# A change to a kernel

A Trainium2 kernel in raw Bass. Each change is traced through the code before it is run; then its result is given, and at the end why.

## The inputs

From the reference program:

~~~python
kernel_name = 'mk_lm_tower_d1_tok_ids768_r4_c03f96'
~~~

The reference program's inputs, by name, type and shape:

~~~text
x: int32 [8, 256]
mask_BS_f1_0: float32 [8, 256]
L0_tok_W3: float32 [64, 5, 3]
L0_tok_W5: float32 [64, 5, 5]
L0_tok_W7: float32 [64, 5, 7]
L0_tok_ln_gamma: float32 [192]
L0_tok_ln_beta: float32 [192]
L0_attn_Wq: float32 [192, 256]
L0_attn_Wk: float32 [192, 256]
L0_attn_Wv: float32 [192, 256]
L0_attn_Wo: float32 [256, 192]
L0_attn_Wg: float32 [192, 192]
L0_ffn_router_w: float32 [192, 8]
L0_ffn_w_gate: float32 [8, 192, 192]
L0_ffn_w_up: float32 [8, 192, 192]
L0_ffn_w_down: float32 [8, 192, 192]
L0_ffn_ws_gate: float32 [192, 768]
L0_ffn_ws_up: float32 [192, 768]
L0_ffn_ws_down: float32 [768, 192]
L0_ffn_sg_w: float32 [192, 1]
L0_ffn_sg_b: float32 [1]
~~~

## The kernel

This version passes the check below. Parts that the changes do not touch are left out, as marked.

~~~python
from contextlib import ExitStack
import concourse.bass as bass
import numpy as np
from concourse import mybir
F32 = mybir.dt.float32
F32R = mybir.dt.float32r
I32 = mybir.dt.int32
U32 = mybir.dt.uint32
ALU = mybir.AluOpType
AX = mybir.AxisListType
ACT = mybir.ActivationFunctionType
AX = mybir.AxisListType
P = 128
B, S, D = 8, 256, 192
TILES = B * S // P
GROUPS = 4
GT = TILES // GROUPS
GN = GT * P
D1 = D - P
HEADS, HD = 4, 64
TAPS, CLS = 7, 5
WIN = TAPS * CLS
EXPERTS, HID = 8, 192
SLOTS = 2 * TILES + EXPERTS - 1
LANES = 3
ROUNDS = SLOTS // LANES
SHARED = 768
HTILES = SHARED // P
CHUNK = 2 * HID
CHUNKS = EXPERTS + 2 * SHARED // CHUNK
ROUTER = 32
WIN_LO = 64
UROWS = WIN_LO + WIN
def pieces(xt, blocks, cols, tok):
    for a, b in ((0, 0), (0, 1), (1, 0), (2, 2), (2, 3)):
        yield xt[:, a, tok], blocks[:, b, cols]
def tower(nc, windows, classes, conv_w, tok_mask, gamma, beta, w_qk, w_vg, w_o, ident_in, w_gu, w_dn, w_sdn,
          w_router, gate_bias, counting, out):
    ctx = ExitStack()
    with ctx:
        def sb(name, shape, dt=F32):
            return ctx.enter_context(nc.sbuf_tensor(name, shape, dt))
        def sem(name):
            return ctx.enter_context(nc.semaphore(name))
        sorted_x = nc.dram_tensor("sorted_x", [SLOTS * P, D], F32, kind="Internal").ap()
        sorted_y = nc.dram_tensor("sorted_y", [SLOTS * P, D], F32, kind="Internal").ap()
        bank = [ctx.enter_context(nc.psum_tensor(f"bank{i}", [P, 512], F32)) for i in range(8)]
        h = sb("h", [P, TILES, D])
        ident = sb("ident", [P, P])
# ... lines 50 to 54 left out
        mean3 = sb("mean3", [P, TILES])
        rstd3 = sb("rstd3", [P, TILES])
        half_neg = sb("half_neg", [P, GT])
        zero = sb("zero", [P, D])
        wgu = sb("wgu", [P, 4, CHUNKS * CHUNK], F32R)
        stage = sb("stage", [P, LANES, 2, CHUNK])
        count = sb("count", [P, P + TILES + EXPERTS + SLOTS])
        below, steps = count[:, 0:P], count[:, P:P + TILES]
        desc, slot_no = count[:, P + TILES:P + TILES + EXPERTS], count[:, P + TILES + EXPERTS:]
        ones = sb("ones", [P, P])
        raw_r = sb("raw_r", [P, 2, ROUTER])
        wr = sb("wr", [P, 4, ROUTER], F32R)
# ... lines 67 to 73 left out
        def sa(name, shape, dt=F32):
            return early.enter_context(nc.sbuf_tensor(name, shape, dt))
# ... lines 76 to 100 left out
        recB = sa("recB", [P, GT, HEADS, HD])
        oT = sa("oT", [P, 2, GN])
        early.close()
        x3 = sb("x3", [P, TILES, D])
        x3t = sb("x3t", [P, 3, B * S], F32R)
        hid = sb("hid", [P, HTILES, GN])
        sg = sb("sg", [P, 2, GN])
        wdn = sb("wdn", [P, EXPERTS, 2, D])
        wsdn = sb("wsdn", [P, HTILES, D])
# ... lines 110 to 115 left out
        one = sb("one", [P, TILES, 1])
        alpha = sb("alpha", [P, 2, TILES])
        taken = sb("taken", [P, TILES, EXPERTS])
        run = sb("run", [P, 2, EXPERTS + TILES, EXPERTS])
# ... lines 120 to 123 left out
        expert = sb("expert", [1, SLOTS], I32)
        pos_f = sb("pos_f", [P, 2, TILES])
        pos = sb("pos", [P, 2, TILES], I32)
        xs = sb("xs", [P, 2, LANES, D])
        xst = sb("xst", [P, 3, LANES * P], F32R)
        sgs = sb("sgs", [P, LANES, HID])
        hs = sb("hs", [P, LANES, HID])
        hsT = sb("hsT", [P, 2, LANES * P])
        ys = sb("ys", [P, LANES, D])
        back = [x3, wgu[:, 0, 0:TILES * D].bitcast(F32).rearrange("p (t d) -> p t d", d=D)]
        s_win0 = sem("s_win0")
        s_win = sem("s_win")
        s_small = sem("s_small")
# ... lines 137 to 177 left out
        s_zx = sem("s_zx")
        s_wst = [sem(f"s_wst{j}") for j in range(LANES)]
        s_ghi = sem("s_ghi")
        s_glo = sem("s_glo")
        s_cst = sem("s_cst")
        s_wr = sem("s_wr")
        s_wdn = sem("s_wdn")
        s_x3 = sem("s_x3")
        s_T3 = sem("s_T3")
        s_hi3 = sem("s_hi3")
# ... lines 188 to 196 left out
        s_cnt = sem("s_cnt")
        s_pos = sem("s_pos")
        s_eid = sem("s_eid")
        s_scat = sem("s_scat")
        s_sgu = sem("s_sgu")
        s_sg = sem("s_sg")
        s_hid = sem("s_hid")
# ... lines 204 to 206 left out
        s_xT = sem("s_xT")
# ... lines 208 to 213 left out
        s_hTc = sem("s_hTc")
        s_dn = sem("s_dn")
        s_ys = sem("s_ys")
        s_st = [sem(f"s_st{j}") for j in range(LANES)]
        s_back = [sem(f"s_back{t}") for t in range(TILES)]
        s_sum = sem("s_sum")
        s_out = sem("s_out")
        def wait(eng, s, value):
            if not isinstance(value, int) or value > 0:
                eng.wait_ge(s, value)
        def wait_apart(eng, s, value):
            eng.wait_ge(s, value)
            eng.sem_inc(s_passed, 1)
        def down_bank(j):
            return bank[4][:, 0:D] if j == 2 else bank[7][:, j * D:(j + 1) * D]
        def gate_of(g, t):
            return gt[:, bass.ds(g % 2, 1), t, :]
        def tile_of(x, g, t):
            return x[:, bass.ds(g * GT + t, 1)]
        block = ctx.enter_context(nc.Block())
        @block.sync
        def _(sp):
            sp.dma_start(cls[:, :], classes).then_inc(s_small, 16)
            sp.dma_start(ids[:, 0, :], windows[:, 0:GN]).then_inc(s_win0, 16)
            sp.dma_start(raw_qk, w_qk).then_inc(s_aw, 16)
            sp.dma_start(raw_vg, w_vg).then_inc(s_aw, 16)
            sp.dma_start(wo[:, :, :], w_o).then_inc(s_idn, 16)
            sp.dma_start(ids[:, 1, :], windows[:, GN:2 * GN]).then_inc(s_win, 16)
            sp.dma_start(count[:, :], counting).then_inc(s_cst, 16)
            sp.dma_start(raw_r[:, :, :], w_router).then_inc(s_cst, 16)
            sp.dma_start(gb[:, :], gate_bias).then_inc(s_cst, 16)
            sp.wait_ge(s_const, 1)
            sp.dma_start(sorted_x.rearrange("(s p) d -> p s d", p=P),
                         zero[:, :].unsqueeze(1).to_broadcast([P, SLOTS, D])).then_inc(s_zx, 16)
            sp.wait_ge(s_wlo, 2)
            for g in range(GROUPS):
                if g in (1, 2):
                    sp.wait_ge(s_oh, g)
                    sp.wait_ge(s_win, 16 * g)
                    sp.dma_start(ids[:, (g + 1) % 2, :], windows[:, (g + 1) * GN:(g + 2) * GN]).then_inc(s_win, 16)
                for j in range(LANES):
                    if g:
                        sp.wait_ge(s_glo, LANES * (g - 1) + j + 1)
                    sp.dma_start(stage[:, j, :, :], w_gu[:, LANES * g + j, :, :]).then_inc(s_wst[j], 16)
            sp.wait_ge(s_pv, 8 * GROUPS)
            sp.dma_start(wsdn[:, :, :], w_sdn).then_inc(s_wdn, 16)
            sp.dma_start(wdn[:, :, :, :], w_dn).then_inc(s_wdn, 16)
            def load(i, odd):
                for j in range(LANES):
                    sp.dma_start(xs[:, odd, j, :], sorted_x[bass.ds((i * LANES + j) * P, P), :]
                                 ).then_inc(s_xl[odd * LANES + j], 16)
            def store(i):
                for j in range(LANES):
                    sp.wait_ge(s_ys, LANES * i + j + 1)
                    sp.dma_start(sorted_y[bass.ds((i * LANES + j) * P, P), :], ys[:, j, :]).then_inc(s_st[j], 16)
            sp.wait_ge(s_scat, 16 * 2 * TILES)
            load(0, 0)
            load(1, 1)
            sp.wait_ge(s_xT, 1)
            load(2, 0)
            with sp.Fori(0, (ROUNDS - 3) // 2) as n:
                for k in range(2):
                    sp.wait_ge(s_xT, 2 * n + k + 2)
                    load(2 * n + k + 3, 1 - k)
                    store(2 * n + k)
            for i in range(ROUNDS - 3, ROUNDS):
                store(i)
            for t in range(TILES):
                sp.wait_ge(s_sum, 2 * t + 2)
                sp.wait_ge(s_shr, t + 1)
                sp.dma_start(out[:, t * D:(t + 1) * D], h[:, t, :]).then_inc(s_out, 16)
            sp.wait_ge(s_out, 16 * TILES)
        @block.gpsimd
        def _(pool):
            pool.memset(zero[:, :], 0.0).then_inc(s_const, 1)
            pool.memset(half_neg[:, :], -0.5).then_inc(s_const, 1)
            pool.memset(qz[:, :, :], 0.0).then_inc(s_const, 1)
            def rsqrt(k, g):
                pool.wait_ge(s_ve[k], g + 1)
                out = rstd[:, k, :] if k < 2 else rstd3[:, bass.ds(g * GT, GT)]
                var = var_eps[:, k, :] if k < 2 else var_eps3[:, bass.ds(g * GT, GT)]
                pool.tensor_tensor(out, var, half_neg[:, :], ALU.pow).then_inc(s_rs[k], 1)
            def affine(g, n):
                wait_apart(pool, s_ev, 8 * g + n + 1)
                diag = sT[:, n % 4, :].rearrange("p (b q) -> p b q", q=P)[:, 0::2, :]
                pool.affine_select(out=diag, in_=diag, compare_op=ALU.is_ge, fill=0.0, base=0,
                                   pattern=[[0, 2], [1, P]], channel_multiplier=-1).then_inc(s_mask, 1)
            def low_chunk(g, j):
                pool.wait_ge(s_ghi, LANES * g + j + 1)
                at = bass.ds((LANES * g + j) * CHUNK, CHUNK)
                pool.tensor_tensor(wgu[:, 1::2, at], stage[:, j, :, :], wgu[:, 0::2, at].bitcast(F32),
                                   ALU.subtract).then_inc(s_glo, 1)
            def attention(g, before, more):
                if before:
                    for j in range(LANES):
                        low_chunk(g - 1, j)
                if more:
                    rsqrt(0, g + 1)
                for n in range(8):
                    affine(g, n)
                    if n == 3 and more:
                        rsqrt(1, g + 1)
                    if n == 4 and not more:
                        rsqrt(2, g - 1)
                if before and more:
                    rsqrt(2, g - 1)
            pool.wait_ge(s_const, 2)
            rsqrt(0, 0)
            pool.memset(vp[:, :, :, :], 1.0).then_inc(s_const, 1)
            pool.memset(ones[:, :], 1.0).then_inc(s_const, 1)
            pool.wait_ge(s_whi, 2)
            pool.tensor_tensor(wvg[:, 1::2, :], raw_vg, wvg[:, 0::2, :].bitcast(F32), ALU.subtract).then_inc(s_wlo, 1)
            rsqrt(1, 0)
            attention(0, False, True)
# ... lines 328 to 332 left out
            rsqrt(2, GROUPS - 1)
            pool.wait_ge(s_zx, 16)
            pool.wait_ge(s_pos, 1)
            for t in range(TILES):
                for k in range(2):
                    pool.indirect_dma_start(out=sorted_x, out_offset=bass.IndirectOffsetOnAxis(
                        ap=pos[:, k, t:t + 1].bitcast(U32), axis=0), in_=x3[:, t, :], in_offset=None,
                        bounds_check=SLOTS * P - 1, oob_is_err=True).then_inc(s_scat, 16)
            for j in range(LANES):
                pool.wait_ge(s_st[j], 16 * ROUNDS)
            for t in range(TILES):
                for k in range(2):
                    pool.indirect_dma_start(out=back[k][:, t, :], out_offset=None, in_=sorted_y,
                                            in_offset=bass.IndirectOffsetOnAxis(
                        ap=pos[:, k, t:t + 1].bitcast(U32), axis=0),
                        bounds_check=SLOTS * P - 1, oob_is_err=True).then_inc(s_back[t], 16)
        @block.scalar
        def _(act):
            act.dma_start(cw[:, :], conv_w).then_inc(s_small, 16)
# ... lines 352 to 355 left out
            def embed(g):
                for t in range(GT):
                    if t % 2 == 0:
                        act.wait_ge(s_conv, 2 * g + t // 2 + 1)
                    act.activation(emb[:, t, :], bank[t // 2][:, (t % 2) * D:(t % 2 + 1) * D], ACT.Copy,
                                   scale=msk[:, bass.ds(g * GT + t, 1)]).then_inc(s_emb, 1)
            def high(g):
                act.wait_ge(s_T, g + 1)
                act.activation(xt[:, 0, :], bank[0][:, :], ACT.Copy).then_inc(s_hi, 1)
                act.activation(xt[0:D1, 2, :], bank[1][0:D1, :], ACT.Copy).then_inc(s_hi, 1)
# ... lines 366 to 381 left out
            def high3(g):
                act.wait_ge(s_T3, g + 1)
                tok = slice(g * GN, (g + 1) * GN)
                act.activation(x3t[:, 0, tok], bank[0][:, :], ACT.Copy).then_inc(s_hi3, 1)
                act.activation(x3t[0:D1, 2, tok], bank[1][0:D1, :], ACT.Copy).then_inc(s_hi3, 1)
# ... lines 387 to 403 left out
            def numerators(g, hd):
                act.wait_ge(s_pv, 8 * g + 2 * hd + 2)
                act.activation(numden[:, hd, :], bank[6 + hd % 2][:, :], ACT.Copy).then_inc(s_nd, 1)
            def high_chunk(g, j):
                act.wait_ge(s_wst[j], 16 * g + 16)
                act.activation(wgu[:, 0::2, bass.ds((LANES * g + j) * CHUNK, CHUNK)], stage[:, j, :, :],
                               ACT.Copy).then_inc(s_ghi, 1)
            def attention(g, more):
                feature_parts(g)
                if more:
                    embed(g + 1)
                values_gates(g)
                heads(g, more)
# ... lines 417 to 432 left out
            def logits(g):
                act.wait_ge(s_lgT, g + 1)
                if g >= 2:
                    act.wait_ge(s_lg, g - 1)
                act.activation(lgT[:, g % 2, :], bank[6][0:ROUTER, :], ACT.Copy).then_inc(s_lgc, 1)
            def shared(g, first, behind):
                for m in range(first, behind):
                    act.wait_ge(s_sgu, HTILES * g + m + 1)
                    wait(act, s_hid, HTILES * g + m - 1)
                    act.activation(sg[:, m % 2, :], bank[2 + 2 * (m % 2)][:, :], ACT.Silu).then_inc(s_sg, 1)
# ... lines 443 to 451 left out
            act.activation(one[:, :, 0], lg[:, :, EXPERTS], ACT.Tanh, bias=half_gb[:, 0:1], scale=0.5).then_inc(s_exp, 1)
            shared(0, 4, HTILES)
            shared(1, 0, HTILES)
            shared(2, 0, 2)
            def high_rows(i):
                act.wait_ge(s_xT, i + 1)
                act.activation(xst[:, 0, :], bank[0][:, 0:LANES * P], ACT.Copy).then_inc(s_xhi, 1)
                act.activation(xst[0:D1, 2, :], bank[1][0:D1, 0:LANES * P], ACT.Copy).then_inc(s_xhi, 1)
            def gate(i, j):
                act.wait_ge(s_gu, LANES * i + j + 1)
                act.activation(sgs[:, j, :], bank[2 + j][:, 0:HID], ACT.Silu).then_inc(s_si, 1)
            def results(i):
                for j in range(LANES):
                    act.wait_ge(s_dn, LANES * i + (2, 2, 3)[j])
                    if not isinstance(i, int) or i:
                        act.wait_ge(s_st[j], 16 * i)
                    act.activation(ys[:, j, :], down_bank(j), ACT.Copy).then_inc(s_ys, 1)
            def round_(i, before, more):
                gate(i, 0)
                gate(i, 1)
                gate(i, 2)
                if more:
                    high_rows(i + 1)
                if before:
                    results(i - 1)
                act.wait_ge(s_hT, i + 1)
                act.activation(hsT[:, 0, :], bank[5][:, 0:LANES * P], ACT.Copy).then_inc(s_hTc, 1)
                act.activation(hsT[0:HID - P, 1, :], bank[6][0:HID - P, 0:LANES * P], ACT.Copy).then_inc(s_hTc, 1)
# ... lines 480 to 482 left out
                round_(i, True, True)
            round_(ROUNDS - 1, True, False)
            results(ROUNDS - 1)
            shared(2, 2, HTILES)
            shared(3, 0, HTILES)
        @block.vector
        def _(dve):
            def make_onehot(g):
                dve.tensor_scalar(onehot[:, :], ids[:, bass.ds(g % 2, 1), :].rearrange("p a n -> p (a n)"), cls[0:UROWS, 0:1], None,
                                  ALU.is_equal).then_inc(s_oh, 1)
            def statistics(k, g, src, eps):
                for t in range(GT):
                    dve.bn_stats(stat[:, k, t, :], src(t)).then_inc(s_bn[k], 1)
                wait_apart(dve, s_bn[k], g * GT + GT)
                for t in range(GT):
                    dve.bn_aggr(mv[:, k, t, :], stat[:, k, t, :]).then_inc(s_mv[k], 1)
                dve.wait_ge(s_mv[k], g * GT + GT)
                dve.tensor_scalar(var_eps[:, k, :] if k < 2 else var_eps3[:, bass.ds(g * GT, GT)], mv[:, k, :, 1], eps, None, ALU.add).then_inc(s_ve[k], 1)
                if k == 2:
                    dve.tensor_copy(mean3[:, bass.ds(g * GT, GT)], mv[:, k, :, 0]).then_inc(s_mean, 1)
            def embedding_norm(g, n):
                dve.wait_ge(s_rs[0], g + 1)
                for t in range(GT):
                    dve.scalar_tensor_tensor(out=emb[:, t, :], in0=emb[:, t, :], scalar=mv[:, 0, t, 0:1],
                                             in1=gam[:, :], op0=ALU.subtract, op1=ALU.mult).then_inc(s_gam, 1)
                for t in range(GT):
                    dve.wait_ge(s_gam, GT * g + t + 1)
                    dve.scalar_tensor_tensor(out=tile_of(h, g, t)[:, 0, :], in0=emb[:, t, :],
                                             scalar=rstd[:, 0, t:t + 1],
                                             in1=bet[:, :], op0=ALU.mult, op1=ALU.add).then_inc(s_h0, 1)
                wait_apart(dve, s_h0, GT * g + GT)
# ... lines 514 to 548 left out
            def residual(g):
                for t in range(GT):
                    dve.wait_ge(s_wo, 2 * g + t // 2 + 1)
                    b = bank[2 + t // 2]
                    gg = gate_of(g, t)[:, 0, :]
                    dve.scalar_tensor_tensor(out=gg, in0=gg, scalar=1.0,
                                             in1=b[:, (t % 2) * D:(t % 2 + 1) * D], op0=ALU.add,
                                             op1=ALU.mult).then_inc(s_wog, 1)
                for t in range(GT):
                    hh = tile_of(h, g, t)
                    dve.wait_ge(s_wog, 4 * g + t + 1)
                    dve.scalar_tensor_tensor(out=hh, in0=gate_of(g, t), scalar=0.5, in1=hh, op0=ALU.mult,
                                             op1=ALU.add).then_inc(s_res, 1)
            def normed3(g):
                dve.wait_ge(s_mean, g + 1)
                dve.wait_ge(s_rs[2], g + 1)
                for t in range(GT * g, GT * g + GT):
                    dve.tensor_scalar(x3[:, t, :], h[:, t, :], mean3[:, t:t + 1], rstd3[:, t:t + 1], ALU.subtract,
                                      ALU.mult).then_inc(s_x3, 1)
            def low3(g):
                dve.wait_ge(s_hi3, 2 * g + 2)
                tok = slice(g * GN, (g + 1) * GN)
                dve.tensor_tensor(x3t[:, 1, tok], bank[0][:, :], x3t[:, 0, tok].bitcast(F32),
                                  ALU.subtract).then_inc(s_lo3, 1)
                dve.tensor_tensor(x3t[D1:P, 2, tok], bank[1][0:D1, :], x3t[0:D1, 2, tok].bitcast(F32),
                                  ALU.subtract).then_inc(s_lo3, 1)
            def logits(g):
                dve.wait_ge(s_lg, g + 1)
# ... lines 577 to 579 left out
            def shared_hidden(g, m):
                dve.wait_ge(s_sg, HTILES * g + m + 1)
                dve.tensor_tensor(hid[:, m, :], bank[3 + 2 * (m % 2)][:, :], sg[:, m % 2, :],
                                  ALU.mult).then_inc(s_hid, 1)
            def attention(g, before, more):
                if more:
                    dve.wait_ge(s_win, 16 * g + 16)
                    make_onehot(g + 1)
                features(g, 0)
                if before:
                    reciprocals(g - 1)
                features(g, 1)
                if before:
                    divide(g - 1)
                if more:
                    wait_apart(dve, s_emb, GT * (g + 2))
                    statistics(0, g + 1, lambda t: emb[:, t, :], 1e-12)
                if not more:
                    normed3(0)
                if before:
                    residual(g - 1)
                if not more:
                    normed3(1)
                if more:
                    embedding_norm(g + 1, 0)
                    statistics(1, g + 1, lambda t: tile_of(h, g + 1, t)[:, 0, :], 1e-5)
                    normed(g + 1)
                    low(g + 1)
                if before:
                    wait_apart(dve, s_res, GT * g)
                    statistics(2, g - 1, lambda t: tile_of(h, g - 1, t)[:, 0, :], 1e-5)
# ... lines 611 to 623 left out
            dve.tensor_tensor(wqk[:, 1::2, :], raw_qk[:, :, :], wqk[:, 0::2, :].bitcast(F32),
                              ALU.subtract).then_inc(s_wlo, 1)
            normed(0)
            low(0)
            dve.wait_ge(s_const, 5)
            attention(0, False, True)
            with dve.Fori(1, GROUPS - 1) as g:
                attention(g, True, True)
            dve.wait_ge(s_wr, 2)
            dve.tensor_tensor(wr[:, 1::2, :], raw_r[:, :, :], wr[:, 0::2, :].bitcast(F32), ALU.subtract).then_inc(s_wr, 1)
            attention(GROUPS - 1, True, False)
            low3(0)
# ... lines 636 to 653 left out
            def step(ins):
                chain[0] += 1
                ins.then_inc(s_r, 1)
                dve.wait_ge(s_r, chain[0])
# ... lines 658 to 715 left out
            step(dve.tensor_reduce(expert_f[:, :, 0], at_slot[:, :, :], AX.X, ALU.add))
            dve.tensor_scalar(expert[:, :], expert_f[:, :, 0], float(EXPERTS - 1), None, ALU.min).then_inc(s_eid, 1)
            def add_shared(g):
                for t in range(GT):
                    if t % 2 == 0:
                        dve.wait_ge(s_sdn, 2 * g + t // 2 + 1)
                    n = GT * g + t
                    dve.scalar_tensor_tensor(out=h[:, n, :], in0=bank[6 + t // 2][:, (t % 2) * D:(t % 2 + 1) * D],
                                             scalar=alpha[:, 0, n:n + 1], in1=h[:, n, :], op0=ALU.mult,
                                             op1=ALU.add).then_inc(s_shr, 1)
            add_shared(0)
            for m in range(HTILES):
                shared_hidden(1, m)
            add_shared(1)
            for m in range(2):
                shared_hidden(2, m)
            def low_rows(i):
                dve.wait_ge(s_xhi, 2 * i + 2)
                dve.tensor_tensor(xst[:, 1, :], bank[0][:, 0:LANES * P], xst[:, 0, :].bitcast(F32),
                                  ALU.subtract).then_inc(s_xlo, 1)
                dve.tensor_tensor(xst[D1:P, 2, :], bank[1][0:D1, 0:LANES * P], xst[0:D1, 2, :].bitcast(F32),
                                  ALU.subtract).then_inc(s_xlo, 1)
            def round_(i, more):
                for j in range(LANES):
                    dve.wait_ge(s_si, LANES * i + j + 1)
                    dve.tensor_tensor(hs[:, j, :], bank[2 + j][:, HID:2 * HID], sgs[:, j, :],
                                      ALU.mult).then_inc(s_hs, 1)
                if more:
                    low_rows(i + 1)
            low_rows(0)
            with dve.Fori(0, ROUNDS - 1) as i:
                round_(i, True)
            round_(ROUNDS - 1, False)
            def add_routed(t):
                dve.wait_ge(s_back[t], 32)
                for k in range(2):
                    if k:
                        dve.wait_ge(s_sum, 2 * t + 1)
                    dve.scalar_tensor_tensor(out=h[:, t, :], in0=back[k][:, t, :], scalar=gates[:, k, t:t + 1],
                                             in1=h[:, t, :], op0=ALU.mult, op1=ALU.add).then_inc(s_sum, 1)
            added = 0
            for g, m, upto in [(2, 2, 0), (2, 3, 0), (2, 4, 1), (2, 5, 4)] + \
                    [(3, m, n) for m, n in enumerate((6, 8, 10, 11, 13, TILES))]:
                shared_hidden(g, m)
                for t in range(added, upto):
                    add_routed(t)
                added = upto
                if m == HTILES - 1:
                    if g == GROUPS - 1:
                        dve.wait_ge(s_sum, 2 * TILES)
                    add_shared(g)
        @block.tensor
        def _(pe):
            def embed(g):
                pe.wait_ge(s_oh, g + 1)
                wait(pe, s_lo, 2 * g)
                for t in range(GT):
                    mm = pe.matmul(bank[t // 2][:, (t % 2) * D:(t % 2 + 1) * D], onehot[:, t * P:(t + 1) * P],
                                   cwr[:, :], start=True, stop=True)
                    if t % 2:
                        mm.then_inc(s_conv, 1)
            def transposes(g):
                pe.wait_ge(s_xn, GT * g + GT)
                for t in range(GT):
                    pe.transpose(bank[0][:, t * P:(t + 1) * P], xn[:, t, 0:P], ident[:, :])
                for t in range(GT):
                    mm = pe.transpose(bank[1][0:D1, t * P:(t + 1) * P], xn[:, t, P:D], ident[:, :])
                mm.then_inc(s_T, 1)
            def scores(g, n):
                hd, b = n // 2, n % 2
                if n >= 2:
                    pe.wait_ge(s_ev, 8 * g + n - 1)
                if n % 4 == 0:
                    pe.wait_ge(s_phi, 6 * g + (3 if n == 0 else 6))
                for kt in range(2):
                    o = b * S + kt * P
                    mm = pe.matmul(bank[4 + n % 2][:, kt * S:kt * S + S - kt * P], kphi[:, hd // 2, o:o + P],
                                   qz[:, hd, o:b * S + S], start=True, stop=True)
                mm.then_inc(s_sc, 1)
# ... lines 795 to 851 left out
            def transposes3(g):
                pe.wait_ge(s_x3, GT * g + GT)
                wait(pe, s_lo3, 2 * g)
                for t in range(GT):
                    pe.transpose(bank[0][:, t * P:(t + 1) * P], x3[:, g * GT + t, 0:P], ident[:, :])
                for t in range(GT):
                    mm = pe.transpose(bank[1][0:D1, t * P:(t + 1) * P], x3[:, g * GT + t, P:D], ident[:, :])
                mm.then_inc(s_T3, 1)
# ... lines 860 to 872 left out
            def counts():
                pe.wait_ge(s_taken, 1)
                m = taken[:, :, :].rearrange("p t e -> p (t e)")
                pe.matmul(bank[0][:, 0:P], below, m, start=True, stop=True)
                pe.matmul(bank[0][:, P:2 * P], ones[:, :], m, start=True, stop=True).then_inc(s_cnt, 1)
            def shared_up(g, m):
                if not isinstance(g, int) or g or m >= 2:
                    pe.wait_ge(s_hid, HTILES * g + m - 1)
                for k in range(2):
                    c = EXPERTS * CHUNK + k * SHARED + m * P
                    for n, (x, w) in enumerate(pieces(x3t, wgu, slice(c, c + P), bass.ds(g * GN, GN))):
                        mm = pe.matmul(bank[2 + 2 * (m % 2) + k][:, :], w, x, start=n == 0, stop=n == 4)
                mm.then_inc(s_sgu, 1)
            def shared_down(g):
                pe.wait_ge(s_hid, HTILES * g + HTILES)
                wait(pe, s_shr, GT * g)
                for t in range(GT):
                    for m in range(HTILES):
                        mm = pe.matmul(bank[6 + t // 2][:, (t % 2) * D:(t % 2 + 1) * D], hid[:, m, t * P:(t + 1) * P],
                                       wsdn[:, m, :], start=m == 0, stop=m == HTILES - 1)
                    if t % 2:
                        mm.then_inc(s_sdn, 1)
            def attention(g, before, more):
                keys_queries(g, 0)
                if before:
                    denominators(g - 1)
                keys_queries(g, 1)
                if more:
                    embed(g + 1)
                if before:
                    spread(g - 1)
                values_gates(g)
                if before:
                    output(g - 1, False)
                for n in range(8):
                    scores(g, n)
                    if n == 6 and more:
                        transposes(g + 1)
                    if n in (2, 4) and not more:
                        transposes3(n // 2 - 1)
                    if n >= 2:
                        if n == 2:
                            pe.wait_ge(s_vg, 12 * g + 12)
                        weighted(g, n - 2)
                weighted(g, 6)
                weighted(g, 7)
# ... lines 919 to 950 left out
            shared_up(0, 5)
            pe.wait_ge(s_lgv, GROUPS)
            counts()
            pe.wait_ge(s_wdn, 32)
            shared_down(0)
            for m in range(HTILES):
                shared_up(1, m)
            shared_down(1)
            for m in range(2):
                shared_up(2, m)
            def rows(i, odd, pair):
                for j in range(LANES):
                    pe.wait_ge(s_xl[odd * LANES + j], 16 * pair + 16)
                for j in range(LANES):
                    pe.transpose(bank[0][:, j * P:(j + 1) * P], xs[:, odd, j, 0:P], ident[:, :])
                for j in range(LANES):
                    mm = pe.transpose(bank[1][0:D1, j * P:(j + 1) * P], xs[:, odd, j, P:D], ident[:, :])
                mm.then_inc(s_xT, 1)
            def expert_of(i, j):
                return pe.value_load(expert[0:1, bass.ds(LANES * i + j, 1)], min_val=0, max_val=EXPERTS - 1)
# ... lines 971 to 980 left out
            def turn(i):
                for j in range(LANES):
                    pe.wait_ge(s_hs, LANES * i + j + 1)
                    pe.transpose(bank[5][:, j * P:(j + 1) * P], hs[:, j, 0:P], ident[:, :])
                    mm = pe.transpose(bank[6][0:HID - P, j * P:(j + 1) * P], hs[:, j, P:HID], ident[:, :])
                mm.then_inc(s_hT, 1)
            def down(i, more):
                for j in range(LANES):
                    e = expert_of(i, j)
                    if j == 0:
                        pe.wait_ge(s_hTc, 2 * i + 2)
                    if j == 2 and more:
                        pe.wait_ge(s_hs, LANES * (i + 1) + 3)
                    for k, r in ((0, P), (1, HID - P)):
                        mm = pe.matmul(down_bank(j), hsT[0:r, k, j * P:(j + 1) * P],
                                       wdn[0:r, bass.ds(e, 1), k, :].rearrange("p a d -> p (a d)"), start=k == 0, stop=k == 1)
                    mm.then_inc(s_dn, 1)
            def round_(i, before, more, odd, pair):
                up(i, 0)
                up(i, 1)
                if more:
                    rows(i + 1, odd, pair)
                up(i, 2)
                if before:
                    down(i - 1, True)
                turn(i)
            pe.wait_ge(s_hid, 2 * HTILES + 2)
            pe.wait_ge(s_eid, 1)
            rows(0, 0, 0)
            round_(0, False, True, 1, 0)
# ... lines 1011 to 1013 left out
            round_(ROUNDS - 2, True, True, 0, (ROUNDS - 1) // 2)
            round_(ROUNDS - 1, True, False, 0, 0)
            down(ROUNDS - 1, False)
            for g in (2, 3):
                for m in range(2 if g == 2 else 0, HTILES):
                    if (g, m) == (2, 3):
                        pe.wait_ge(s_ys, SLOTS)
                    shared_up(g, m)
                shared_down(g)
def lay_out(x, mask, W3, W5, W7, gamma, beta, Wq, Wk, Wv, Wo, Wg, router_w, w_gate, w_up, w_down, ws_gate,
            ws_up, ws_down, sg_w, sg_b):
    half = TAPS // 2
    padded = np.full((B, S + 2 * half), -1, x.dtype)
    padded[:, half:half + S] = x
    windows = np.stack([padded[:, k:k + S].reshape(-1) for k in range(TAPS) for _ in range(CLS)])
    conv = np.zeros((TAPS, CLS, D), W3.dtype)
    for n, w in enumerate((W3, W5, W7)):
        k = w.shape[2]
        conv[half - k // 2:half + k // 2 + 1, :, 64 * n:64 * n + 64] = w.transpose(2, 1, 0)
    classes = np.zeros((P, 1), np.float32)
    for lo in (0, WIN_LO):
        classes[lo:lo + WIN, 0] = np.tile(np.arange(CLS), TAPS)
    def doubled(w, pad):
        return np.concatenate([w, np.full((WIN_LO - WIN, w.shape[1]), pad, w.dtype), w])
    def twice(w):
        return np.ascontiguousarray(np.stack([w[:P], np.concatenate([w[P:], w[P:]])], axis=1))
    qk = np.concatenate([Wk[:, :P], Wq[:, :P], Wk[:, P:], Wq[:, P:]], axis=1)
    vg = np.concatenate([Wv, Wg], axis=1)
    gu = np.concatenate([w_gate, w_up], axis=2).transpose(1, 0, 2).reshape(D, EXPERTS * CHUNK)
    gu = np.concatenate([gu, ws_gate, ws_up], axis=1)
    dn = np.zeros((P, EXPERTS, 2, D), w_down.dtype)
    dn[:, :, 0] = w_down[:, :P].transpose(1, 0, 2)
    dn[:HID - P, :, 1] = w_down[:, P:].transpose(1, 0, 2)
    router = np.zeros((D, ROUTER), router_w.dtype)
    router[:, :EXPERTS] = router_w
    router[:, EXPERTS:EXPERTS + 1] = sg_w
    counting = np.concatenate([np.triu(np.ones((P, P)), 1)] + [
        np.broadcast_to(row, (P, len(row))) for row in
        (np.arange(TILES) * P, np.arange(EXPERTS, 0, -1), np.arange(SLOTS))], axis=1).astype(np.float32)
    return {
        "windows": doubled(windows, -1), "classes": classes, "conv_w": doubled(conv.reshape(WIN, D), 0),
        "tok_mask": np.ascontiguousarray(mask.reshape(TILES, P).T),
        "gamma": np.ascontiguousarray(np.broadcast_to(gamma, (P, D))),
        "beta": np.ascontiguousarray(np.broadcast_to(beta, (P, D))),
        "w_qk": twice(qk), "w_vg": twice(vg),
        "w_o": np.ascontiguousarray(Wo.reshape(2, P, D).transpose(1, 0, 2)),
        "ident_in": np.eye(P, dtype=np.float32),
        "w_gu": np.ascontiguousarray(twice(gu).reshape(P, 2, CHUNKS, CHUNK).transpose(0, 2, 1, 3)),
        "w_dn": dn, "w_sdn": np.ascontiguousarray(ws_down.reshape(HTILES, P, D).transpose(1, 0, 2)),
        "w_router": twice(router), "gate_bias": np.ascontiguousarray(np.broadcast_to(sg_b, (P, 1))),
        "counting": counting,
    }
_ORDER = ["x", "mask_BS_f1_0", "L0_tok_W3", "L0_tok_W5", "L0_tok_W7", "L0_tok_ln_gamma", "L0_tok_ln_beta",
# ... lines 1067 to 1069 left out
def kernel(**inputs):
# ... lines 1071 to 1074 left out
    args = [nc.dram_tensor(f"{name}_dram", a.shape, mybir.dt.from_np(a.dtype), kind="ExternalInput").ap()
            for name, a in arrays.items()]
    out = nc.dram_tensor("out_dram", (P, TILES * D), F32, kind="ExternalOutput").ap()
# ... lines 1078 to 1082 left out
~~~

## The check

Each version is built for the chip and then run in the instruction-level simulator with its race detector on. The run must end, and the outputs must be finite and agree with the reference within bounds. A version can fail by a data race, a semaphore race, a deadlock, NaN or inf, wrong values, a read of memory that it has not written, or a refusal by the build. The simulator fills memory that was never written with NaN and refuses most reads of bytes that still belong to an earlier tile.

## Change 1, to the kernel above

~~~diff
--- before.py
+++ after.py
@@ -42,8 +42,8 @@
             return ctx.enter_context(nc.sbuf_tensor(name, shape, dt))
         def sem(name):
             return ctx.enter_context(nc.semaphore(name))
-        sorted_x = nc.dram_tensor("sorted_x", [SLOTS * P, D], F32, kind="Internal").ap()
-        sorted_y = nc.dram_tensor("sorted_y", [SLOTS * P, D], F32, kind="Internal").ap()
+        sorted_x = nc.dram_tensor("sorted_x", [SLOTS * P, D + 1], F32, kind="Internal").ap()
+        routed = nc.dram_tensor("routed", [1 + 2 * TILES * P, D], F32, kind="Internal").ap()
         bank = [ctx.enter_context(nc.psum_tensor(f"bank{i}", [P, 512], F32)) for i in range(8)]
         h = sb("h", [P, TILES, D])
         ident = sb("ident", [P, P])
@@ -55,12 +55,14 @@
         mean3 = sb("mean3", [P, TILES])
         rstd3 = sb("rstd3", [P, TILES])
         half_neg = sb("half_neg", [P, GT])
-        zero = sb("zero", [P, D])
+        zero = sb("zero", [P, D + 1])
         wgu = sb("wgu", [P, 4, CHUNKS * CHUNK], F32R)
         stage = sb("stage", [P, LANES, 2, CHUNK])
-        count = sb("count", [P, P + TILES + EXPERTS + SLOTS])
+        count = sb("count", [P, P + 2 * TILES + EXPERTS + SLOTS])
         below, steps = count[:, 0:P], count[:, P:P + TILES]
-        desc, slot_no = count[:, P + TILES:P + TILES + EXPERTS], count[:, P + TILES + EXPERTS:]
+        desc, slot_no = count[:, P + TILES:P + TILES + EXPERTS], \
+            count[:, P + TILES + EXPERTS:P + TILES + EXPERTS + SLOTS]
+        token_no = count[:, P + TILES + EXPERTS + SLOTS:]
         ones = sb("ones", [P, P])
         raw_r = sb("raw_r", [P, 2, ROUTER])
         wr = sb("wr", [P, 4, ROUTER], F32R)
@@ -101,7 +103,7 @@
         recB = sa("recB", [P, GT, HEADS, HD])
         oT = sa("oT", [P, 2, GN])
         early.close()
-        x3 = sb("x3", [P, TILES, D])
+        x3 = sb("x3", [P, TILES, D + 1])
         x3t = sb("x3t", [P, 3, B * S], F32R)
         hid = sb("hid", [P, HTILES, GN])
         sg = sb("sg", [P, 2, GN])
@@ -124,13 +126,15 @@
         expert = sb("expert", [1, SLOTS], I32)
         pos_f = sb("pos_f", [P, 2, TILES])
         pos = sb("pos", [P, 2, TILES], I32)
-        xs = sb("xs", [P, 2, LANES, D])
+        xs = sb("xs", [P, 2, LANES, D + 1])
+        dest_f = sb("dest_f", [P, 2, LANES])
+        dest = sb("dest", [P, 2, LANES], I32)
         xst = sb("xst", [P, 3, LANES * P], F32R)
         sgs = sb("sgs", [P, LANES, HID])
         hs = sb("hs", [P, LANES, HID])
         hsT = sb("hsT", [P, 2, LANES * P])
         ys = sb("ys", [P, LANES, D])
-        back = [x3, wgu[:, 0, 0:TILES * D].bitcast(F32).rearrange("p (t d) -> p t d", d=D)]
+        back = [wgu[:, k, 0:TILES * D].bitcast(F32).rearrange("p (t d) -> p t d", d=D) for k in range(2)]
         s_win0 = sem("s_win0")
         s_win = sem("s_win")
         s_small = sem("s_small")
@@ -181,6 +185,7 @@
         s_glo = sem("s_glo")
         s_cst = sem("s_cst")
         s_wr = sem("s_wr")
+        s_wsdn = sem("s_wsdn")
         s_wdn = sem("s_wdn")
         s_x3 = sem("s_x3")
         s_T3 = sem("s_T3")
@@ -197,7 +202,11 @@
         s_cnt = sem("s_cnt")
         s_pos = sem("s_pos")
         s_eid = sem("s_eid")
-        s_scat = sem("s_scat")
+        s_scat0 = sem("s_scat0")
+        s_scat1 = sem("s_scat1")
+        s_no = sem("s_no")
+        s_kept = sem("s_kept")
+        s_dest = sem("s_dest")
         s_sgu = sem("s_sgu")
         s_sg = sem("s_sg")
         s_hid = sem("s_hid")
@@ -215,7 +224,7 @@
         s_dn = sem("s_dn")
         s_ys = sem("s_ys")
         s_st = [sem(f"s_st{j}") for j in range(LANES)]
-        s_back = [sem(f"s_back{t}") for t in range(TILES)]
+        s_back = [sem(f"s_back{g}") for g in range(GROUPS)]
         s_sum = sem("s_sum")
         s_out = sem("s_out")
         def wait(eng, s, value):
@@ -244,7 +253,7 @@
             sp.dma_start(gb[:, :], gate_bias).then_inc(s_cst, 16)
             sp.wait_ge(s_const, 1)
             sp.dma_start(sorted_x.rearrange("(s p) d -> p s d", p=P),
-                         zero[:, :].unsqueeze(1).to_broadcast([P, SLOTS, D])).then_inc(s_zx, 16)
+                         zero[:, :].unsqueeze(1).to_broadcast([P, SLOTS, D + 1])).then_inc(s_zx, 16)
             sp.wait_ge(s_wlo, 2)
             for g in range(GROUPS):
                 if g in (1, 2):
@@ -256,28 +265,29 @@
                         sp.wait_ge(s_glo, LANES * (g - 1) + j + 1)
                     sp.dma_start(stage[:, j, :, :], w_gu[:, LANES * g + j, :, :]).then_inc(s_wst[j], 16)
             sp.wait_ge(s_pv, 8 * GROUPS)
-            sp.dma_start(wsdn[:, :, :], w_sdn).then_inc(s_wdn, 16)
+            sp.dma_start(wsdn[:, :, :], w_sdn).then_inc(s_wsdn, 16)
             sp.dma_start(wdn[:, :, :, :], w_dn).then_inc(s_wdn, 16)
             def load(i, odd):
                 for j in range(LANES):
                     sp.dma_start(xs[:, odd, j, :], sorted_x[bass.ds((i * LANES + j) * P, P), :]
                                  ).then_inc(s_xl[odd * LANES + j], 16)
-            def store(i):
-                for j in range(LANES):
-                    sp.wait_ge(s_ys, LANES * i + j + 1)
-                    sp.dma_start(sorted_y[bass.ds((i * LANES + j) * P, P), :], ys[:, j, :]).then_inc(s_st[j], 16)
-            sp.wait_ge(s_scat, 16 * 2 * TILES)
+            sp.wait_ge(s_scat0, 16 * TILES)
+            sp.wait_ge(s_scat1, 16 * TILES)
             load(0, 0)
             load(1, 1)
-            sp.wait_ge(s_xT, 1)
+            sp.wait_ge(s_kept, 1)
             load(2, 0)
             with sp.Fori(0, (ROUNDS - 3) // 2) as n:
                 for k in range(2):
-                    sp.wait_ge(s_xT, 2 * n + k + 2)
+                    sp.wait_ge(s_kept, 2 * n + k + 2)
                     load(2 * n + k + 3, 1 - k)
-                    store(2 * n + k)
-            for i in range(ROUNDS - 3, ROUNDS):
-                store(i)
+            for j in range(LANES):
+                sp.wait_ge(s_st[j], 16 * ROUNDS)
+            for g in range(GROUPS):
+                for k in range(2):
+                    row = 1 + (k * GROUPS + g) * GN
+                    sp.dma_start(back[k][:, g * GT:(g + 1) * GT, :],
+                                 routed[row:row + GN, :].rearrange("(t p) d -> p t d", p=P)).then_inc(s_back[g], 16)
             for t in range(TILES):
                 sp.wait_ge(s_sum, 2 * t + 2)
                 sp.wait_ge(s_shr, t + 1)
@@ -333,19 +343,23 @@
             rsqrt(2, GROUPS - 1)
             pool.wait_ge(s_zx, 16)
             pool.wait_ge(s_pos, 1)
-            for t in range(TILES):
-                for k in range(2):
+            for k in range(2):
+                pool.wait_ge(s_no, k + 1)
+                for t in range(TILES):
                     pool.indirect_dma_start(out=sorted_x, out_offset=bass.IndirectOffsetOnAxis(
                         ap=pos[:, k, t:t + 1].bitcast(U32), axis=0), in_=x3[:, t, :], in_offset=None,
-                        bounds_check=SLOTS * P - 1, oob_is_err=True).then_inc(s_scat, 16)
-            for j in range(LANES):
-                pool.wait_ge(s_st[j], 16 * ROUNDS)
-            for t in range(TILES):
+                        bounds_check=SLOTS * P - 1, oob_is_err=True).then_inc((s_scat0, s_scat1)[k], 16)
+            def store(i, odd):
+                wait_apart(pool, s_dest, i + 1)
+                for j in range(LANES):
+                    wait_apart(pool, s_ys, LANES * i + j + 1)
+                    pool.indirect_dma_start(out=routed, out_offset=bass.IndirectOffsetOnAxis(
+                        ap=dest[:, odd, j:j + 1].bitcast(U32), axis=0), in_=ys[:, j, :], in_offset=None,
+                        bounds_check=2 * TILES * P, oob_is_err=True).then_inc(s_st[j], 16)
+            with pool.Fori(0, ROUNDS // 2) as n:
                 for k in range(2):
-                    pool.indirect_dma_start(out=back[k][:, t, :], out_offset=None, in_=sorted_y,
-                                            in_offset=bass.IndirectOffsetOnAxis(
-                        ap=pos[:, k, t:t + 1].bitcast(U32), axis=0),
-                        bounds_check=SLOTS * P - 1, oob_is_err=True).then_inc(s_back[t], 16)
+                    store(2 * n + k, k)
+            store(ROUNDS - 1, 0)
         @block.scalar
         def _(act):
             act.dma_start(cw[:, :], conv_w).then_inc(s_small, 16)
@@ -452,7 +466,7 @@
             act.activation(one[:, :, 0], lg[:, :, EXPERTS], ACT.Tanh, bias=half_gb[:, 0:1], scale=0.5).then_inc(s_exp, 1)
             shared(0, 4, HTILES)
             shared(1, 0, HTILES)
-            shared(2, 0, 2)
+            shared(2, 0, HTILES)
             def high_rows(i):
                 act.wait_ge(s_xT, i + 1)
                 act.activation(xst[:, 0, :], bank[0][:, 0:LANES * P], ACT.Copy).then_inc(s_xhi, 1)
@@ -483,7 +497,6 @@
                 round_(i, True, True)
             round_(ROUNDS - 1, True, False)
             results(ROUNDS - 1)
-            shared(2, 2, HTILES)
             shared(3, 0, HTILES)
         @block.vector
         def _(dve):
@@ -563,7 +576,7 @@
                 dve.wait_ge(s_mean, g + 1)
                 dve.wait_ge(s_rs[2], g + 1)
                 for t in range(GT * g, GT * g + GT):
-                    dve.tensor_scalar(x3[:, t, :], h[:, t, :], mean3[:, t:t + 1], rstd3[:, t:t + 1], ALU.subtract,
+                    dve.tensor_scalar(x3[:, t, 0:D], h[:, t, :], mean3[:, t:t + 1], rstd3[:, t:t + 1], ALU.subtract,
                                       ALU.mult).then_inc(s_x3, 1)
             def low3(g):
                 dve.wait_ge(s_hi3, 2 * g + 2)
@@ -596,10 +609,9 @@
                     statistics(0, g + 1, lambda t: emb[:, t, :], 1e-12)
                 if not more:
                     normed3(0)
+                    normed3(1)
                 if before:
                     residual(g - 1)
-                if not more:
-                    normed3(1)
                 if more:
                     embedding_norm(g + 1, 0)
                     statistics(1, g + 1, lambda t: tile_of(h, g + 1, t)[:, 0, :], 1e-5)
@@ -629,6 +641,8 @@
             attention(0, False, True)
             with dve.Fori(1, GROUPS - 1) as g:
                 attention(g, True, True)
+            dve.wait_ge(s_cst, 48)
+            dve.tensor_copy(x3[:, :, D], token_no).then_inc(s_no, 1)
             dve.wait_ge(s_wr, 2)
             dve.tensor_tensor(wr[:, 1::2, :], raw_r[:, :, :], wr[:, 0::2, :].bitcast(F32), ALU.subtract).then_inc(s_wr, 1)
             attention(GROUPS - 1, True, False)
@@ -724,46 +738,51 @@
                                              scalar=alpha[:, 0, n:n + 1], in1=h[:, n, :], op0=ALU.mult,
                                              op1=ALU.add).then_inc(s_shr, 1)
             add_shared(0)
-            for m in range(HTILES):
-                shared_hidden(1, m)
-            add_shared(1)
-            for m in range(2):
-                shared_hidden(2, m)
-            def low_rows(i):
+            dve.wait_ge(s_scat0, 16 * TILES)
+            dve.tensor_scalar(x3[:, :, D], x3[:, :, D], float(TILES * P), None, ALU.add).then_inc(s_no, 1)
+            for g in (1, 2):
+                for m in range(HTILES):
+                    shared_hidden(g, m)
+                add_shared(g)
+            def low_rows(i, odd):
                 dve.wait_ge(s_xhi, 2 * i + 2)
+                dve.tensor_copy(dest_f[:, odd, :], xs[:, odd, :, D]).then_inc(s_kept, 1)
                 dve.tensor_tensor(xst[:, 1, :], bank[0][:, 0:LANES * P], xst[:, 0, :].bitcast(F32),
                                   ALU.subtract).then_inc(s_xlo, 1)
                 dve.tensor_tensor(xst[D1:P, 2, :], bank[1][0:D1, 0:LANES * P], xst[0:D1, 2, :].bitcast(F32),
                                   ALU.subtract).then_inc(s_xlo, 1)
-            def round_(i, more):
+            def round_(i, more, odd):
+                dve.wait_ge(s_kept, i + 1)
+                if not isinstance(i, int) or i >= 2:
+                    for j in range(LANES):
+                        dve.wait_ge(s_st[j], 16 * (i - 1))
+                dve.tensor_copy(dest[:, odd, :], dest_f[:, odd, :]).then_inc(s_dest, 1)
                 for j in range(LANES):
                     dve.wait_ge(s_si, LANES * i + j + 1)
                     dve.tensor_tensor(hs[:, j, :], bank[2 + j][:, HID:2 * HID], sgs[:, j, :],
                                       ALU.mult).then_inc(s_hs, 1)
                 if more:
-                    low_rows(i + 1)
-            low_rows(0)
-            with dve.Fori(0, ROUNDS - 1) as i:
-                round_(i, True)
-            round_(ROUNDS - 1, False)
+                    low_rows(i + 1, 1 - odd)
+            low_rows(0, 0)
+            round_(0, True, 0)
+            round_(1, True, 1)
+            with dve.Fori(1, ROUNDS // 2) as n:
+                for k in range(2):
+                    round_(2 * n + k, True, k)
+            round_(ROUNDS - 1, False, 0)
             def add_routed(t):
-                dve.wait_ge(s_back[t], 32)
+                dve.wait_ge(s_back[t // GT], 32)
                 for k in range(2):
                     if k:
                         dve.wait_ge(s_sum, 2 * t + 1)
                     dve.scalar_tensor_tensor(out=h[:, t, :], in0=back[k][:, t, :], scalar=gates[:, k, t:t + 1],
                                              in1=h[:, t, :], op0=ALU.mult, op1=ALU.add).then_inc(s_sum, 1)
-            added = 0
-            for g, m, upto in [(2, 2, 0), (2, 3, 0), (2, 4, 1), (2, 5, 4)] + \
-                    [(3, m, n) for m, n in enumerate((6, 8, 10, 11, 13, TILES))]:
-                shared_hidden(g, m)
-                for t in range(added, upto):
+            for m in range(HTILES):
+                shared_hidden(GROUPS - 1, m)
+                for t in {2: range(0, 4), 3: range(4, 8), 4: range(8, 12), 5: range(12, TILES)}.get(m, ()):
                     add_routed(t)
-                added = upto
-                if m == HTILES - 1:
-                    if g == GROUPS - 1:
-                        dve.wait_ge(s_sum, 2 * TILES)
-                    add_shared(g)
+            dve.wait_ge(s_sum, 2 * TILES)
+            add_shared(GROUPS - 1)
         @block.tensor
         def _(pe):
             def embed(g):
@@ -908,8 +927,8 @@
                     scores(g, n)
                     if n == 6 and more:
                         transposes(g + 1)
-                    if n in (2, 4) and not more:
-                        transposes3(n // 2 - 1)
+                    if n in (2, 5) and not more:
+                        transposes3(n // 3)
                     if n >= 2:
                         if n == 2:
                             pe.wait_ge(s_vg, 12 * g + 12)
@@ -951,13 +970,13 @@
             shared_up(0, 5)
             pe.wait_ge(s_lgv, GROUPS)
             counts()
-            pe.wait_ge(s_wdn, 32)
+            pe.wait_ge(s_wsdn, 16)
             shared_down(0)
-            for m in range(HTILES):
-                shared_up(1, m)
-            shared_down(1)
-            for m in range(2):
-                shared_up(2, m)
+            for g in (1, 2):
+                for m in range(HTILES):
+                    shared_up(g, m)
+                shared_down(g)
+            pe.wait_ge(s_wdn, 16)
             def rows(i, odd, pair):
                 for j in range(LANES):
                     pe.wait_ge(s_xl[odd * LANES + j], 16 * pair + 16)
@@ -1004,7 +1023,6 @@
                 if before:
                     down(i - 1, True)
                 turn(i)
-            pe.wait_ge(s_hid, 2 * HTILES + 2)
             pe.wait_ge(s_eid, 1)
             rows(0, 0, 0)
             round_(0, False, True, 1, 0)
@@ -1014,12 +1032,11 @@
             round_(ROUNDS - 2, True, True, 0, (ROUNDS - 1) // 2)
             round_(ROUNDS - 1, True, False, 0, 0)
             down(ROUNDS - 1, False)
-            for g in (2, 3):
-                for m in range(2 if g == 2 else 0, HTILES):
-                    if (g, m) == (2, 3):
-                        pe.wait_ge(s_ys, SLOTS)
-                    shared_up(g, m)
-                shared_down(g)
+            for m in range(HTILES):
+                if m == 1:
+                    pe.wait_ge(s_ys, SLOTS)
+                shared_up(GROUPS - 1, m)
+            shared_down(GROUPS - 1)
 def lay_out(x, mask, W3, W5, W7, gamma, beta, Wq, Wk, Wv, Wo, Wg, router_w, w_gate, w_up, w_down, ws_gate,
             ws_up, ws_down, sg_w, sg_b):
     half = TAPS // 2
@@ -1049,7 +1066,8 @@
     router[:, EXPERTS:EXPERTS + 1] = sg_w
     counting = np.concatenate([np.triu(np.ones((P, P)), 1)] + [
         np.broadcast_to(row, (P, len(row))) for row in
-        (np.arange(TILES) * P, np.arange(EXPERTS, 0, -1), np.arange(SLOTS))], axis=1).astype(np.float32)
+        (np.arange(TILES) * P, np.arange(EXPERTS, 0, -1), np.arange(SLOTS))]
+        + [1 + np.arange(TILES * P).reshape(TILES, P).T], axis=1).astype(np.float32)
     return {
         "windows": doubled(windows, -1), "classes": classes, "conv_w": doubled(conv.reshape(WIN, D), 0),
         "tok_mask": np.ascontiguousarray(mask.reshape(TILES, P).T),
~~~

### Trace

1. Hunks in order.
- `sorted_x`, `zero`, `x3` and `xs` rows grow to D+1. `sorted_y` becomes `routed` with 4097 rows.
- `count` gains 16 columns, `token_no`. `slot_no` gets an end.
- `dest_f` and `dest` are new. `back` becomes `wgu[:, 0]` and `wgu[:, 1]`.
- Semaphores: `s_wsdn`, `s_scat0/1`, `s_no`, `s_kept` and `s_dest` are new; `s_back` is now one per group.
- SP: stores leave, loads wait on `s_kept`, and plain loads of `routed` fill `back`.
- Pool: scatters are ordered by k, and result stores are indirect.
- Scalar: `shared(2, 0, HTILES)` moves ahead of the rounds.
- Vector: `token_no` copy, `normed3(1)` moved up, group 2 before the rounds, dest copies, new tail order.
- Tensor: `transposes3(1)` at n == 5, group 2 first, waits changed, shorter tail.
- Host: `counting` gets token numbers.

2. Do the numbers address the right rows? `1 + np.arange(TILES * P).reshape(TILES, P).T` gives 1 + 128t + p, from 1 to 2048. The later addition of 2048 gives 2049 to 4096. The load uses `row = 1 + (k * GROUPS + g) * GN` with `"(t p) d -> p t d"`: k=0, g=0 starts at 1; k=1, g=3 starts at 3585 and ends at 4096. `bounds_check=2 * TILES * P` is 4096, the last row of 4097. Float32 holds these integers exactly. The width 128+16+8+39+16 matches both the host array and `count`. Every token row is written once, so `back` reads no unwritten row.

3. Who writes column D before its readers? `dve.wait_ge(s_cst, 48)` covers all three constant loads, then `tensor_copy(x3[:, :, D], token_no)` raises `s_no` to 1. Pool waits for 1 before the k=0 scatters. Vector waits `s_scat0 >= 256`, the full total of 16 DMAs, before adding 2048, and Pool waits for `s_no` 2 before k=1. The two scatter halves have separate semaphores, so neither total can be met by the other. Padding rows come from the 193-wide `zero` write, and `s_zx` is awaited first.

4. `x3` lies where early tensors lay. The column copy now touches all 16 tiles before `attention(GROUPS - 1)`, at byte 768 + 772t, and `normed3(1)` runs before `residual(2)`. Is an early tensor there still live? The declarations in lines 76 to 100 are left out, so the layout cannot be formed. Group 3's embedding and its `low(3)` are already issued by then, but this remains open.

5. The `xs` ring. ROUNDS is 13. `low_rows(i)` waits `s_xhi >= 2i+2`, copies column D and increments `s_kept`. The first reload, `load(2, 0)`, waits for 1. In the loop n=0,k=0 waits for 2 and loads round 3 into slot 1, last used by round 1. A middle trip n=2,k=1 waits for 7 and loads round 8 into slot 0, used by round 6. The last, n=4,k=1, waits for 11 and loads round 12 into slot 0 after round 10. PE's transposes precede `s_xT`, then `s_xhi`, then `s_kept`, so both readers of the slot have finished.

6. The `dest` ring. `round_(i)` waits `s_kept >= i+1`, which closes the same-engine read of `dest_f`. From i=2 it waits `s_st[j] >= 16*(i-1)`: at 2 that is 16, store 0; at 7 it is 96, store 5; at 12 it is 176, store 10. Those are exactly the earlier users of the slot. Pool covers rounds 0 to 11 in six trips and then 12, with matching parity. Can one lane have two DMAs on `s_st[j]`? Scalar writes `ys` for round i only after `16 * i`, and Pool waits `s_ys` for it, so increments do not mix. `dest_f` is rewritten in round i by `low_rows(i+1)` after the copy in round i-1; the chain `s_hs`, PE, `s_gu`, `s_si` separates them.

7. `back`: TILES*D = 3072 equals EXPERTS*CHUNK = 8*384, so only the expert columns are overwritten, not the shared weights from 3072 on. SP waits for all `s_st` at 208. Each store follows `s_ys`, which follows `s_dn`, which follows the expert matmuls. Both loads per group increment `s_back[g]`, and `add_routed` waits for the full 32.

8. PE lost `pe.wait_ge(s_hid, 2 * HTILES + 2)`. What guards the round banks? `shared_down(2)` waits `s_hid >= 18`, so the readers of banks 2 to 5 are done. Banks 6 and 7 hold its result, read by `add_shared(2)`. `turn(0)` writes 5 and 6 only after `s_hs >= 1`, and Vector issues that multiply after `add_shared(2)`; its queue is strict FIFO. Bank 7 in `down` comes later still. In the tail m=0 uses banks 2 and 3, released by `turn(12)`; m=1 uses 4 and 5 behind `s_ys >= 39`. `shared_down(3)` waits `s_hid` 24 and `s_shr` 12. No bank clash appears.

9. Deadlock. Scalar, PE and Vector all treat group 1, then group 2, then the rounds. Vector's wait on `s_scat0` needs Pool, which needs `s_zx`, `s_pos` and `s_no` 1, all produced earlier. `transposes3(n // 3)` gives 0 at n=2 and 1 at n=5. Its `s_lo3` wait of 2 needs `low3(0)` after Vector's attention, whose printed waits do not need scores 5. Scalar's place for `high3(1)` is in left-out lines. The `s_wsdn` and `s_wdn` waits of 16 match one DMA each.

10. Space: growth is about 64 + 64 + 4 + 24 + 24 + 24 bytes; the total cannot be formed. The new operands are SBUF copies, an fp32 to int32 copy, and SWDGE scatters of equal dtype; all are legal for their engines.

11. Row 0 of `routed`. 39*128 - 4096 = 896 padding rows all carry dest 0. Stores of lanes 0, 1 and 2 of a round have no completion wait between them, so several DMAs write row 0 unordered; the Trainium skill, in "DMA: Bandwidth & Descriptors", says that DMAs through one engine or queue are not ordered and that a repeated index in one scatter keeps one writer's data. Does this harm values? SP reads from row 1 on, so row 0 is never read and the outputs do not depend on the winner. As memory accesses these are still unordered writes to the same bytes. Whether the detector compares the rows of indirect writes on one Pool queue is not shown by the printed lines. This is not closed.

12. Weighing. Indices, rings, counts and banks all close. The riskiest new access is the multiple writing of dump row 0; for values it is closed by `row = 1 + (k * GROUPS + g) * GN`, while for the detector it remains the main risk. The `x3` overlap with early tensors ranks next. The forecast is a pass, with a data race as the likeliest alternative.

Verdict before the run: it passes the check (chance of passing: 66 in 100).

### Result

The version failed with a data race.

~~~text
RaceCondition: Single-core race (core 0)
WRITE(routed) without proper synchronization with prior op WRITE(routed) that updates s_st1 to 112, but this WRITE only waited on s_st1 >= 96. Both are SDMA packets (numbered per (queue, engine) ring, over the whole run, in the order their producers registered them): prior is packets on SWDGE queue 0 (qPoolDynamic) engines 8,9,10,11,12,13,14,15 (#51 on engine 0); current is packets on SWDGE queue 0 (qPoolDynamic) engines 14,15 (#52 on engine 0): the two DMAs spray these bytes over their engines differently (or the simulator does not know which engine moves which byte of one of them, as for a D [cut]
Prior Instruction I-562 :  PL DMACopy out=[dt.float32@routed_set:[[192, 4097], [1, 192]]] in=[dt.float32@ys_set+192:[[576, 128], [1, 192]], dt.uint32@dest_set+1:[[6, 128], [1, 1]], R[Pool_val_4096_560]] queue=qPoolDynamic mode=Copy oob_is_err=True cce_op=AluOpType.bypass single_packet=False ant_dge_precooked=False  update:S[s_st1]+=16
Current Instruction I-569 :  PL DMACopy out=[dt.float32@routed_set:[[192, 4097], [1, 192]]] in=[dt.float32@ys_set+384:[[576, 128], [1, 192]], dt.uint32@dest_set+2:[[6, 128], [1, 1]], R[Pool_val_4096_567]] queue=qPoolDynamic mode=Copy oob_is_err=True cce_op=AluOpType.bypass single_packet=False ant_dge_precooked=False  update:S[s_st2]+=16
~~~

## Trying a fix

Step 11 found this: dump row 0. `s_st1` at 112 is lane 1's store of round 6; lane 2's store, raising `s_st2`, knows only 96, rounds 0 to 5. The message is cut. Padding needs rows distinct per lane and partition; `max` supplies them without serializing stores.

~~~diff
--- before.py
+++ after.py
@@ -44,5 +44,5 @@
             return ctx.enter_context(nc.semaphore(name))
         sorted_x = nc.dram_tensor("sorted_x", [SLOTS * P, D + 1], F32, kind="Internal").ap()
-        routed = nc.dram_tensor("routed", [1 + 2 * TILES * P, D], F32, kind="Internal").ap()
+        routed = nc.dram_tensor("routed", [1 + LANES * P + 2 * TILES * P, D], F32, kind="Internal").ap()
         bank = [ctx.enter_context(nc.psum_tensor(f"bank{i}", [P, 512], F32)) for i in range(8)]
         h = sb("h", [P, TILES, D])
@@ -286,5 +286,5 @@
             for g in range(GROUPS):
                 for k in range(2):
-                    row = 1 + (k * GROUPS + g) * GN
+                    row = 1 + LANES * P + (k * GROUPS + g) * GN
                     sp.dma_start(back[k][:, g * GT:(g + 1) * GT, :],
                                  routed[row:row + GN, :].rearrange("(t p) d -> p t d", p=P)).then_inc(s_back[g], 16)
@@ -356,5 +356,5 @@
                     pool.indirect_dma_start(out=routed, out_offset=bass.IndirectOffsetOnAxis(
                         ap=dest[:, odd, j:j + 1].bitcast(U32), axis=0), in_=ys[:, j, :], in_offset=None,
-                        bounds_check=2 * TILES * P, oob_is_err=True).then_inc(s_st[j], 16)
+                        bounds_check=LANES * P + 2 * TILES * P, oob_is_err=True).then_inc(s_st[j], 16)
             with pool.Fori(0, ROUNDS // 2) as n:
                 for k in range(2):
@@ -643,5 +643,5 @@
                 attention(g, True, True)
             dve.wait_ge(s_cst, 48)
-            dve.tensor_copy(x3[:, :, D], token_no).then_inc(s_no, 1)
+            dve.tensor_scalar(x3[:, :, D], token_no, float(LANES * P), None, ALU.add).then_inc(s_no, 1)
             dve.wait_ge(s_wr, 2)
             dve.tensor_tensor(wr[:, 1::2, :], raw_r[:, :, :], wr[:, 0::2, :].bitcast(F32), ALU.subtract).then_inc(s_wr, 1)
@@ -757,5 +757,5 @@
                     for j in range(LANES):
                         dve.wait_ge(s_st[j], 16 * (i - 1))
-                dve.tensor_copy(dest[:, odd, :], dest_f[:, odd, :]).then_inc(s_dest, 1)
+                dve.tensor_tensor(dest[:, odd, :], dest_f[:, odd, :], token_no[:, 0:LANES], ALU.max).then_inc(s_dest, 1)
                 for j in range(LANES):
                     dve.wait_ge(s_si, LANES * i + j + 1)
~~~

Padding in lane j goes to row 1 + 128j + p, rows 1 to 384; tokens take 385 to 4480, so `max` leaves them alone. One lane's stores of successive rounds are ordered by Scalar's wait on `s_st[j]`, then `s_ys`. SBUF does not grow and no count changes. What remains is a later fault that the race hid, for instance in the tail. Chance of passing: 86 in 100.

The patched version passed the check.

The pass confirms row 0 as the shared row: the patch gives padding separate rows and adds no wait between lanes; it was not run on a chip. It cures the fault, and also ends the repeated index inside one scatter. Lanes may still overlap. The cost is 384 more DRAM rows in `routed`, with row 0 now unused. The five edits were run together, so none is proven alone. No other printed scatter shows the slip.

## Why change 1 failed

Two DMAs that write the same bytes need a completion wait, or for these Pool stores an explicit drain on Pool, to order them; the Trainium skill gives the wait in "DMA: Bandwidth & Descriptors". Sharing the Pool queue does not replace it, and the race exists whether or not the bytes are read later.

Before the change each store had its own 128 rows of `sorted_y`, chosen by slot, so padding needed no shared row.

On a chip only row 0 would be written in no fixed order, and `row = 1 + (k * GROUPS + g) * GN` never reads it, so by the code only the checker objects (not run).

The trace in hindsight. Step 11 reached the exact cause: "Stores of lanes 0, 1 and 2 of a round have no completion wait between them, so several DMAs write row 0 unordered". It then treated the dead row as a softener and left the detector as unknown, and step 12 forecast a pass although step 11 had ended with "This is not closed."

The printed `store(i, odd)` shows the gap: it waits on `s_dest` and `s_ys` only.

Step 12 also called the dump row closed for values, which is right, but the check as stated fails on a data race whatever the values. Step 6 followed the per-lane semaphores only for reuse of `dest` and `ys` and for their own counts, never for the rows of `routed` across lanes. Its counts of 16, 96 and 176 hold, as do the 896 rows of step 11 and the ring counts of step 5. The patched version leaves those waits as they are and changes only the destinations.

To carry over. When two DMAs can write the same bytes, as scatters do that send padding to one shared dump row, look for a completion wait that orders them, directly or through other engines, or give each its own bytes. Unordered writes fail a race check even if nobody reads the row.
